# A change to a kernel

A Trainium2 kernel in raw Bass. Each change is traced through the code before it is run; then its result is given, and at the end why.

## The inputs

From the reference program:

~~~python
kernel_name = 'mk_adaln_ffn_d1_seqx_r4_e3015e'
_drawn_inputs = setup_inputs
def setup_inputs(seed: int=0):
    np.random.seed(seed)
    _w = jnp.asarray
    def _rec_inputs():
        import jax
        import jax.numpy as jnp
        _rk = jax.random.key(seed)
        x = -7.109e-05 + 0.9999 * jax.random.normal(jax.random.fold_in(_rk, 1), (64, 64, 1024), jnp.float32)
        _lenS = 64 - jax.random.randint(jax.random.fold_in(_rk, 7), (64,), 0, max(1, 64 // 4) + 1, jnp.int32)
        _lenS2 = 64 - jax.random.randint(jax.random.fold_in(_rk, 8), (64,), 0, max(1, 64 // 4) + 1, jnp.int32)
        itok_B_0_15 = jax.random.randint(jax.random.fold_in(_rk, 11), (64,), 0, 16, jnp.int32)
        return (x, itok_B_0_15)
    x, itok_B_0_15 = _rec_inputs()
    def _L0_cond_setup():
        import jax, jax.numpy as jnp
        import numpy as np
        NUM_CONDITIONS = 16
        IN_CH = 64
        OUT_CH = 64
        B = 64
        T = 1024
        key = jax.random.key(seed)
        k_x, k_w, k_c = jax.random.split(key, 3)
        x = jax.random.normal(k_x, (B, IN_CH, T), dtype=jnp.float32)
        bound = float(np.sqrt(6.0 / IN_CH))
        weights = jax.random.uniform(k_w, (NUM_CONDITIONS, IN_CH, OUT_CH), dtype=jnp.float32, minval=-bound, maxval=bound)
        condition = jax.random.randint(k_c, (B,), 0, NUM_CONDITIONS, dtype=jnp.int64)
        return {'x': x, 'weights': weights, 'condition': condition}
    _L0_cond_all = _L0_cond_setup()
    _L0_cond_in = {k: v for k, v in _L0_cond_all.items() if k in ('weights',)}
    del _L0_cond_all
    def _L0_ffn_setup():
        import jax, jax.numpy as jnp
        import numpy as np
        B, S, D_IN, D_OUT = (2, 512, 1024, 1024)
        E, K, R = (8, 2, 16)
        SCALING = 32.0 / 16.0
        key = jax.random.key(seed)
        ks = jax.random.split(key, 6)
        x = jax.random.normal(ks[0], (B, S, D_IN), dtype=jnp.float32)
        gate_w = jax.random.normal(ks[1], (E, D_IN), dtype=jnp.float32) * 0.02
        base_w = jax.random.normal(ks[2], (D_OUT, D_IN), dtype=jnp.float32) * 0.02
        base_b = jax.random.normal(ks[3], (D_OUT,), dtype=jnp.float32) * 0.02
        lora_A = jax.random.normal(ks[4], (E, R, D_IN), dtype=jnp.float32) * 0.02
        lora_B = jax.random.normal(ks[5], (E, D_OUT, R), dtype=jnp.float32) * 0.02
        return {'x': x, 'gate_w': gate_w, 'base_w': base_w, 'base_b': base_b, 'lora_A': lora_A, 'lora_B': lora_B}
    _L0_ffn_all = _L0_ffn_setup()
    _L0_ffn_in = {k: v for k, v in _L0_ffn_all.items() if k in ('gate_w', 'base_w', 'base_b', 'lora_A', 'lora_B')}
    del _L0_ffn_all
    return {'x': x, 'itok_B_0_15': itok_B_0_15, 'L0_cond_weights': _L0_cond_in['weights'], 'L0_ffn_gate_w': _L0_ffn_in['gate_w'], 'L0_ffn_base_w': _L0_ffn_in['base_w'], 'L0_ffn_base_b': _L0_ffn_in['base_b'], 'L0_ffn_lora_A': _L0_ffn_in['lora_A'], 'L0_ffn_lora_B': _L0_ffn_in['lora_B']}
def setup_inputs(seed=0):
    import zlib
    import numpy as np
    out = dict(_drawn_inputs(seed))
    spreads = {}
    factors = {'L0_ffn_base_b': 4.057}
    for name, (base, spread) in spreads.items():
        noise = np.random.default_rng([zlib.crc32(name.encode()), seed]).standard_normal(out[name].shape)
        drawn = base * np.exp(spread * noise) if base else spread * noise
        out[name] = jnp.asarray(drawn.astype(out[name].dtype))
    for name, factor in factors.items():
        out[name] = (out[name] * factor).astype(out[name].dtype)
    return out
~~~

## The kernel

This version passes the check below. Parts that the changes do not touch are left out, as marked.

~~~python
from contextlib import ExitStack
import concourse.bass as bass
from concourse import mybir
ALU = mybir.AluOpType
ACT = mybir.ActivationFunctionType
F32 = mybir.dt.float32
F32R = mybir.dt.float32r
I32 = mybir.dt.int32
AX_X = mybir.AxisListType.X
P = 128
TOP_K = 2
SCALING = 32.0 / 16.0
BW = 384
SQ = 32
QUARTERS = P // SQ
B11, B21, B22, T1, T2, T3, T4 = range(7)
S1, S2, S3, S4 = range(4)
def adaln_ffn_kernel(
    nc: bass.Bass,
    x: bass.AP,
    x_first: bass.AP,
    condition: bass.AP,
    cond_w: bass.AP,
    w_plain: bass.AP,
    w_quads: bass.AP,
    lora_b: bass.AP,
    base_b: bass.AP,
    out: bass.AP,
    scratch: bass.AP,
    y_scratch: bass.AP,
):
    B, CH, T = x.shape
    O = out.shape[2]
    ER = lora_b.shape[0]
    KT, _, NP = w_plain.shape
    TAIL = O - 2 * BW
    NE = NP - TAIL - ER
    RANK = ER // NE
    CONDITIONS = cond_w.shape[1] // CH
    PAIRS = B * CH // P
# ... lines 41 to 47 stand in the diff
    RANKS = (TAIL, TAIL + ER)
    GATES = (TAIL + ER, NP)
    C11, C12, C21, C22 = 2, 3, 4, 5
    x_pairs = x.rearrange("(n two) c t -> n (two c) t", two=2)
    x_first_pairs = x_first.rearrange("(n two) c t -> n (two c) t", two=2)
    out_pairs = out.rearrange("(n two) c o -> n (two c) o", two=2)
    with ExitStack() as ctx:
        room = {}
        def sb(name, shape, dt):
            room[name] = (nc.sbuf_base + 31) // 32 * 32
            return ctx.enter_context(nc.sbuf_tensor(name, shape, dt))
        def over(name, shape, place, skip=0):
            return nc.alloc_sbuf_tensor_at(name, shape, F32, offset=room[place] + skip)
        def sem(name):
            return ctx.enter_context(nc.semaphore(name))
        t_hi = sb("t_hi", [P, 7, HALF_K, BW], F32R)
        t_lo = sb("t_lo", [P, 7, HALF_K, BW], F32R)
        r_hi = sb("r_hi", [P, KT, PITCH], F32R)[:, :, 0:NP]
        r_lo = sb("r_lo", [P, KT, PITCH], F32R)[:, :, 0:NP]
        lb_hi = sb("lb_hi", [P, O], F32R)
        lb_lo = sb("lb_lo", [P, O], F32R)
        bias = sb("bias", [P, O], F32)
        cw_parts = sb("cw_parts", [P, 2, cond_w.shape[1]], F32R)
        cond_sb = sb("cond_sb", [1, B], I32)
        earlier = sb("earlier", [P, NE, NE], F32)
# ... lines 73 to 79 stand in the diff
        y_lo = sb("y_lo", [P, 2, KT, P], F32R)
        s_hi = sb("s_hi", [P, 4, HALF_K, P], F32R)
        s_lo = sb("s_lo", [P, 4, HALF_K, P], F32R)
        logits_sb = sb("logits_sb", [P, 2, NE], F32)
        top = sb("top", [P, 2], F32)
        below = sb("below", [P, 2, NE], F32)
        exps = sb("exps", [P, 2, NE], F32)
        greater = sb("greater", [P, 2, NE, NE], F32)
        ties = sb("ties", [P, 2, NE, NE], F32)
        rank = sb("rank", [P, 2, NE], F32)
        chosen = sb("chosen", [P, 2, NE], F32)
# ... lines 91 to 96 stand in the diff
        lowT_lo = sb("lowT_lo", [P, 2, P], F32R)
        t_raw = over("t_raw", [P, 7, HALF_K, BW], "t_lo")
        r_raw = over("r_raw", [P, KT, PITCH], "r_lo")[:, :, 0:NP]
        lb_raw = over("lb_raw", [P, O], "lb_lo")
        cw = over("cw", [P, cond_w.shape[1]], "cw_parts", 4 * cond_w.shape[1])
# ... lines 102 to 107 stand in the diff
        b12_hi = s_hi[:, 0:3, :, :].rearrange("p a k m -> p (a k m)").rearrange("p (k n) -> p k n", n=BW)
        b12_lo = s_lo[:, 0:3, :, :].rearrange("p a k m -> p (a k m)").rearrange("p (k n) -> p k n", n=BW)
        raw_11 = t_raw[:, T1, :, :]
        raw_12 = t_raw[:, T3, :, :]
        raw_22 = t_raw[:, T2, :, :]
# ... lines 113 to 116 left out
        r_in = [sem(f"r_in{k}") for k in range(KT)]
        quad_in = [sem(f"quad_in{i}") for i in range(4)]
        lb_in = sem("lb_in")
        bias_in = sem("bias_in")
        x_in = [sem(f"x_in{i}") for i in range(SLOTS)]
# ... lines 122 to 128 stand in the diff
        consts_ready = sem("consts_ready")
        cw_hi_ready = sem("cw_hi_ready")
        cw_ready = sem("cw_ready")
        r_hi_ready = sem("r_hi_ready")
        r_ready = sem("r_ready")
# ... lines 134 to 138 left out
        lb_hi_ready = sem("lb_hi_ready")
        lb_ready = sem("lb_ready")
        first_mixed = sem("first_mixed")
        x_hi_ready = sem("x_hi_ready")
        x_split = sem("x_split")
# ... lines 144 to 150 stand in the diff
        y_ready = sem("y_ready")
        s_sum = sem("s_sum")
        s_hi_ready = sem("s_hi_ready")
        s_ready = sem("s_ready")
        prod_done = sem("prod_done")
# ... lines 156 to 178 left out
        bias_added = sem("bias_added")
        res_ready = sem("res_ready")
        def turned_half(i, h):
            return y_turned[:, i, :, h * HALF_K:(h + 1) * HALF_K, :].rearrange("p g k m -> p k g m")
        def first_out(c, h):
            return mixed[:, h, :] if c == 0 else acc[:, C11 + h, :]
        def in_groups(part):
# ... lines 186 to 191 stand in the diff
        WARM = 12
        MOVES = QUARTERS
        CW_HALVES = (slice(0, CONDITIONS * CH // 2), slice(CONDITIONS * CH // 2, CONDITIONS * CH))
        @block.sync
        def _(sp):
            def load_x(j, c):
                sp.dma_start(x_sb[:, slot(c), :], x_pairs[6 * j + c]).then_inc(x_in[slot(c)], 16)
            def load_quad(i, room):
                sp.dma_start(room, w_quads[i]).then_inc(quad_in[i], 16)
            sp.dma_start(cond_sb[:, :], condition).then_inc(cond_in, 16)
            sp.dma_start(first_x[:, 0, :], x_first_pairs[0]).then_inc(first_in[0], 16)
            for k in range(KT):
                sp.dma_start(r_raw[:, k, :], w_plain[k]).then_inc(r_in[k], 16)
                if k == 3:
                    sp.dma_start(first_x[:, 1, :], x_first_pairs[1]).then_inc(first_in[1], 16)
# ... lines 207 to 212 left out
            sp.dma_start(lb_raw[:, :], lora_b).then_inc(lb_in, 16)
            sp.dma_start(bias[:, :], base_b.partition_broadcast(P)).then_inc(bias_in, 16)
            sp.wait_ge(first_mixed, 4)
            load_x(0, 0)
            load_x(0, 1)
            def store(j, u, i):
                s = 3 * j + u
# ... lines 220 to 233 stand in the diff
            def step(j, u, ahead=True, load=True):
                s = 3 * j + u
                if u > 0:
                    for i in range(2):
                        store(j, u - 1, i)
                if ahead:
                    move(j, u, 0)
                if load:
                    for i in range(2 if u > 0 else 1):
                        if u > 0:
                            sp.wait_ge(stored[i], 16 * s)
                        load_x(j, 2 * u + 4 + i)
                if ahead:
# ... lines 247 to 252 left out
            with sp.Fori(0, LOOPS) as j:
# ... lines 254 to 258 left out
            step(0, LAST, ahead=False, load=False)
            store(0, LAST, 0)
            for n, cols in enumerate((slice(BW, O), slice(0, BW))):
                sp.wait_ge(res_ready, 2 * LAST + 2 + n)
                sp.dma_start(out_pairs[2 * LAST + 1, :, cols], x_sb[:, slot(2 * LAST + 1), cols]).then_inc(stored[1], 16)
            for i in range(2):
                sp.wait_ge(stored[i], 16 * (STEPS + i))
        @block.gpsimd
        def _(pool):
            nc.gpsimd.memset(zeros, 0.0).then_inc(zeros_ready, 1)
            nc.gpsimd.memset(w_pair, 0.0).then_inc(w_zero, 1)
            nc.gpsimd.memset(earlier[:, :, :], 0.0).then_inc(ident_zero, 1)
            pool.wait_ge(ident_zero, 1)
            for e in range(1, NE):
                nc.gpsimd.memset(earlier[:, e, 0:e], 1.0).then_inc(consts_ready, 1)
# ... lines 274 to 290 stand in the diff
            pool.wait_ge(cond_in, 16)
            lower = [pool.value_load(cond_sb[0:1, 2 * c:2 * c + 1], min_val=0, max_val=CONDITIONS - 1)
                     for c in range(2)]
            pool.wait_ge(cw_in, 16)
            pool.wait_ge(w_zero, 1)
            for c in range(2):
# ... lines 297 to 325 stand in the diff
                        pool.wait_ge(y_ready, 10)
                if ahead:
                    add_bias(j, u + 1, 0)
                    add_bias(j, u + 1, 1)
            step(0, 0)
# ... lines 331 to 337 left out
            step(0, LAST - 1, split=False)
        @block.scalar
        def _(act):
            act.dma_start(cw[:, :], cond_w).then_inc(cw_in, 16)
            def r_high(k):
                act.wait_ge(r_in[k], 16)
                nc.scalar.copy(r_hi[:, k, :], r_raw[:, k, :]).then_inc(r_hi_ready, 1)
            def quad_high(i, high, whole):
                act.wait_ge(quad_in[i], 16)
                nc.scalar.copy(high, whole).then_inc(quad_hi_ready, 1)
            def t_high(n, a):
                act.wait_ge(t_sum, n)
                nc.scalar.copy(t_hi[:, a, :, :], t_raw[:, a, :, :]).then_inc(t_hi_ready, 1)
            def y_high_first(c, h):
# ... lines 352 to 371 stand in the diff
            def turn_low_out(j, u):
                s = 3 * j + u
                act.wait_ge(squares_ready, s + 1)
                act.dma_start(scratch, low_turns[:, :, :, :].rearrange("p g n m -> p (g n m)")) \
                    .then_inc(squares_out, 16)
            def turn_low_in(j, u):
                s = 3 * j + u
                act.wait_ge(squares_out, 16 * s + 16)
                squares = scratch.rearrange("(q a) (g c) -> g a q c", q=QUARTERS, g=QUARTERS)
                for g in range(QUARTERS):
                    act.dma_start(low_turns[g * SQ:(g + 1) * SQ, :, :, :].rearrange("a q n m -> a q (n m)"),
                                 squares[g]).then_inc(lowT_in, 16)
            def lowT_high(j, u):
                s = 3 * j + u
                act.wait_ge(lowT_in, 64 * s + 64)
                if u > 0:
                    act.wait_ge(lora_done, 2 * s)
                nc.scalar.copy(lowT_hi[:, :, :].rearrange("p n (q m) -> p q n m", m=SQ), low_turns[:, :, :, :]) \
                    .then_inc(lowT_hi_ready, 1)
            def y_high(j, u, i, h):
                s = 3 * j + u
                act.wait_ge(turned, 4 * s + 2 * i + h + 1)
                act.wait_ge(prod_done, 7 * s + ((5, 7), (3, 7), (2, 4))[min(u, 2)][i])
                nc.scalar.copy(in_groups(y_hi[:, i, h * HALF_K:(h + 1) * HALF_K, :]), turned_half(i, h)) \
                    .then_inc(y_hi_ready, 1)
            def s_high(j, u):
                s = 3 * j + u
                for a in range(4):
                    act.wait_ge(s_sum, 4 * (s - 2) + a + 1)
                    nc.scalar.copy(s_hi[:, a, :, :], s_raw[:, a, :, :]).then_inc(s_hi_ready, 1)
# ... lines 402 to 406 left out
                r_high(k)
            for i, cols in enumerate(CW_HALVES):
                act.wait_ge(cw_in, 16)
                nc.scalar.copy(cw_parts[:, 0, cols], cw[:, cols]).then_inc(cw_hi_ready, 1)
            y_high_first(1, 0)
# ... lines 412 to 460 stand in the diff
                    y_high(j, u, 1, 1)
            step(0, 1)
            step(0, 2)
            with act.Fori(0, LOOPS) as j:
# ... lines 465 to 468 left out
            step(0, LAST - 1, split=False)
            step(0, LAST, ahead=False, split=False)
        @block.vector
        def _(dve):
            def r_low(k):
                dve.wait_ge(r_hi_ready, k + 1)
                nc.vector.tensor_tensor(r_lo[:, k, :], r_raw[:, k, :], r_hi[:, k, :].bitcast(F32),
                                        ALU.subtract).then_inc(r_ready, 1)
            def y_low_first(c, h):
                dve.wait_ge(y_hi_ready, 2 * c + h + 1)
                ks = slice(h * HALF_K, (h + 1) * HALF_K)
                nc.vector.tensor_tensor(y_lo[:, c, ks, :], first_out(c, h).rearrange("p (k m) -> p k m", m=P),
                                        y_hi[:, c, ks, :].bitcast(F32), ALU.subtract).then_inc(y_ready, 1)
            def quad_low(i, low_part, whole, high):
                dve.wait_ge(quad_hi_ready, i + 1)
                nc.vector.tensor_tensor(low_part, whole, high.bitcast(F32), ALU.subtract).then_inc(quad_ready, 1)
            def t_add(n, a, one, other):
                dve.wait_ge(quad_ready, 4)
                if n > 1:
                    dve.wait_ge(t_sum, n - 1)
                nc.vector.tensor_tensor(t_raw[:, a, :, :], one, other, ALU.subtract).then_inc(t_sum, 1)
            def t_low(n, a):
# ... lines 491 to 500 stand in the diff
                if u > 1:
                    dve.wait_ge(s_sum, 4 * (s - 1))
                elif u == 1:
                    dve.wait_ge(y_ready, 8)
                for h in range(2):
                    ks = slice(h * HALF_K, (h + 1) * HALF_K)
                    nc.vector.transpose(y_turned[:, i, :, ks, :], y_moved[:, :, ks, :]).then_inc(turned, 1)
            def y_low(j, u, i, h):
                dve.wait_ge(y_hi_ready, 12 * j + 4 * u + 4 + 2 * i + h + 1)
                ks = slice(h * HALF_K, (h + 1) * HALF_K)
                nc.vector.tensor_tensor(in_groups(y_lo[:, i, ks, :]), turned_half(i, h),
                                        in_groups(y_hi[:, i, ks, :].bitcast(F32)), ALU.subtract).then_inc(y_ready, 1)
            def make_sums(j, u):
                s = 3 * j + u
                dve.wait_ge(turned, 4 * s)
                dve.wait_ge(prod_done, 7 * s)
                n = 4 * (s - 2)
                nc.vector.tensor_tensor(in_groups(s_raw[:, S1, :, :]), turned_half(1, 0), turned_half(1, 1), ALU.add) \
                    .then_inc(s_sum, 1)
                dve.wait_ge(s_sum, n + 1)
                nc.vector.tensor_tensor(in_groups(s_raw[:, S2, :, :]), in_groups(s_raw[:, S1, :, :]), turned_half(0, 0),
                                        ALU.subtract).then_inc(s_sum, 1)
                nc.vector.tensor_tensor(in_groups(s_raw[:, S3, :, :]), turned_half(0, 0), turned_half(1, 0),
                                        ALU.subtract).then_inc(s_sum, 1)
                dve.wait_ge(s_sum, n + 2)
                nc.vector.tensor_tensor(in_groups(s_raw[:, S4, :, :]), turned_half(0, 1), in_groups(s_raw[:, S2, :, :]),
                                        ALU.subtract).then_inc(s_sum, 1)
            def s_low(j, u, a):
# ... lines 529 to 531 left out
                nc.vector.tensor_tensor(s_lo[:, a, :, :], s_raw[:, a, :, :], s_hi[:, a, :, :].bitcast(F32),
                                        ALU.subtract).then_inc(s_ready, 1)
            def rank_gates(j, u):
# ... lines 535 to 544 left out
                nc.vector.tensor_tensor(below[:, :, :], logits_sb[:, :, :],
                                        top[:, :].unsqueeze(2).broadcast_to([P, 2, NE]), ALU.subtract) \
# ... lines 547 to 553 left out
                nc.vector.tensor_tensor(greater[:, :, :, :], greater[:, :, :, :], ties[:, :, :, :], ALU.add) \
# ... lines 555 to 579 left out
            def lowT_low(j, u):
                dve.wait_ge(lowT_hi_ready, 3 * j + u + 1)
                nc.vector.tensor_tensor(lowT_lo[:, :, :].rearrange("p n (q m) -> p q n m", m=SQ), low_turns[:, :, :, :],
                                        lowT_hi[:, :, :].bitcast(F32).rearrange("p n (q m) -> p q n m", m=SQ),
                                        ALU.subtract).then_inc(lowT_ready, 1)
            def take(j, u, n, product, pair, lo, hi):
                s = 3 * j + u
                dve.wait_ge(prod_done, 7 * s + product)
                dve.wait_ge(bias_added, 2 * s + pair + 1)
                if n == 3:
                    dve.wait_ge(taken, 4 * (s - 2) + 2)
                part = x_sb[:, slot(2 * u + pair), lo:hi].rearrange("p (b m) -> p b m", m=BW)
                whole = acc[:, C22:C22 + 1, 0:BW].broadcast_to([P, (hi - lo) // BW, BW])
                nc.vector.tensor_tensor(part, whole, part, ALU.add).then_inc(taken, 1)
            def finish_tails(j, u):
                s = 3 * j + u
                dve.wait_ge(plain_lora_done, s + 1)
                dve.wait_ge(bias_added, 2 * s + 2)
                part = x_sb[:, slot(2 * u):slot(2 * u) + 2, 2 * BW:O]
                nc.vector.tensor_tensor(part, acc[:, 0:2, 0:TAIL], part, ALU.add).then_inc(tails_added, 1)
            def finish_pair(j, u, i):
                s = 3 * j + u
                dve.wait_ge(lora_done, 2 * s + i + 1)
                if u > 1:
                    dve.wait_ge(taken, 4 * (s - 2) + (4, 3)[i])
                else:
                    dve.wait_ge(bias_added, 2 * s + i + 1)
                part = x_sb[:, slot(2 * u + i), 0:2 * BW].rearrange("p (b m) -> p b m", b=2)
                nc.vector.tensor_tensor(part, acc[:, C11 + 2 * i:C11 + 2 * i + 2, 0:BW], part, ALU.add) \
                    .then_inc(res_ready, 1)
# ... lines 610 to 614 left out
            for c in range(2):
                nc.vector.tensor_copy(w_pair[CH:P, c, CH:P], cw[CH:P, bass.ds(upper[c] * CH, CH)]) \
# ... lines 617 to 626 left out
            y_low_first(1, 1)
            quad_low(0, t_lo[:, B11, :, :], raw_11, t_hi[:, B11, :, :])
            for i, cols in enumerate(CW_HALVES):
                dve.wait_ge(cw_hi_ready, i + 1)
# ... lines 631 to 654 stand in the diff
            t_add(1, T1, raw_12, raw_11)
            def sums_step(j, u):
                t_add(2, T3, raw_22, raw_12)
# ... lines 658 to 664 stand in the diff
                turn(j, u, 0)
                y_low(j, u, 0, 0)
# ... lines 667 to 673 stand in the diff
                finish_pair(j, u, 0)
                finish_pair(j, u, 1)
            def step(j, u, ahead=True, split=True):
                make_sums(j, u)
                for a in (S2, S3, S4, S1):
                    s_low(j, u, a)
# ... lines 680 to 712 stand in the diff
            with dve.Fori(0, LOOPS) as j:
                for u in (3, 4, 5):
                    step(j, u)
            step(0, LAST - 3)
            step(0, LAST - 2)
            step(0, LAST - 1, split=False)
            step(0, LAST, ahead=False, split=False)
            take(0, LAST, 3, 6, 0, BW, 2 * BW)
            finish_pair(0, LAST, 0)
            for n, (bank, cols) in enumerate(((C22, slice(BW, 2 * BW)), (C21, slice(0, BW)))):
                dve.wait_ge(lora_done, 2 * LAST + 2 + n)
                part = x_sb[:, slot(2 * LAST + 1), cols]
                nc.vector.tensor_tensor(part, acc[:, bank, 0:BW], part, ALU.add) \
                    .then_inc(res_ready, 1)
        @block.tensor
        def _(pe):
            def plain(i, k, product, last=2):
                y_part, w_part = ((y_hi, r_hi), (y_hi, r_lo), (y_lo, r_hi))[product]
                return nc.tensor.matmul(acc[:, i, 0:NP], y_part[:, i, k, :], w_part[:, k, :],
                                        start=(k == 0 and product == 0), stop=(k == KT - 1 and product == last))
            def multiply(bank, left, right, first=True, ks=range(HALF_K)):
                left_hi, left_lo = left
                right_hi, right_lo = right
                for k in ks:
                    for n, (l, r) in enumerate(((left_hi, right_hi), (left_hi, right_lo), (left_lo, right_hi))):
                        done = nc.tensor.matmul(acc[:, bank, 0:BW], l[:, k, :], r[:, k, :],
# ... lines 739 to 741 left out
            def half(i, h):
                ks = slice(h * HALF_K, (h + 1) * HALF_K)
# ... lines 744 to 747 left out
                return t_hi[:, a, :, :], t_lo[:, a, :, :]
            def mix_first(c, h):
                x_blocks = first_x[:, c, :].rearrange("p (k m) -> p k m", m=P)
                for k in range(HALF_K):
# ... lines 752 to 768 stand in the diff
                                            start=False, stop=(n == 2), skip_group_check=True)
                return last
            def plain_pair(j, u, i):
                s = 3 * j + u
# ... lines 773 to 780 left out
            def plain_experts():
                experts(0, 0, 2 * BW, O)
                experts(1, 1, 2 * BW, O).then_inc(plain_lora_done, 1)
            def first_step():
                for k in range(KT):
# ... lines 786 to 788 left out
                    plain(0, k, 0, last=1)
                    if k % HALF_K == 0:
                        pe.wait_ge(y_ready, k // HALF_K + 1)
                    plain(0, k, 2, last=1)
# ... lines 793 to 798 left out
                    if k > 0:
                        pe.wait_ge(r_ready, k)
                        plain(0, k - 1, 1, last=1)
                pe.wait_ge(r_ready, KT)
                plain(0, KT - 1, 1, last=1)
                for k in range(KT):
                    if k % HALF_K == 0:
                        pe.wait_ge(y_ready, 2 + k // HALF_K + 1)
                    for product in range(3):
                        done = plain(1, k, product)
                done.then_inc(plain_done, 1)
# ... lines 810 to 825 stand in the diff
                all_experts()
# ... lines 827 to 841 stand in the diff
                pe.wait_ge(lowT_ready, s + 1)
                all_experts()
            def all_experts():
                plain_experts()
                for i in range(2):
                    experts(i, C11 + 2 * i, 0, BW)
                    experts(i, C11 + 2 * i + 1, BW, 2 * BW).then_inc(lora_done, 1)
            def step(j, u, ahead=True):
# ... lines 850 to 862 stand in the diff
                    pe.wait_ge(t_ready, 2)
                multiply(C22, summed(S2), factor(T2), first=False).then_inc(prod_done, 1)
# ... lines 865 to 870 stand in the diff
                pe.wait_ge(s_ready, 4 * (s - 2) + 2)
                pe.wait_ge(taken, 4 * (s - 2) + 2)
                multiply(C22, summed(S3), factor(T3), first=False).then_inc(prod_done, 1)
                pe.wait_ge(s_ready, 4 * (s - 2) + 3)
# ... lines 875 to 879 left out
                multiply(C22, summed(S1), factor(T1)).then_inc(prod_done, 1)
                pe.wait_ge(lowT_ready, s + 1)
                plain_experts()
                experts(0, C11, 0, BW)
                experts(0, C12, BW, 2 * BW).then_inc(lora_done, 1)
                experts(1, C21, 0, BW)
                pe.wait_ge(taken, 4 * (s - 1))
                experts(1, C22, BW, 2 * BW).then_inc(lora_done, 1)
            def last_products(j, u):
# ... lines 889 to 894 left out
                multiply(C21, half(1, 1), factor(T4), ks=range(HALF_K // 2))
                pe.wait_ge(lowT_ready, s + 1)
                plain_experts()
                experts(0, C11, 0, BW)
                pe.wait_ge(s_ready, 4 * (s - 1))
                pe.wait_ge(taken, 4 * (s - 2) + 3)
                multiply(C22, summed(S1), factor(T1)).then_inc(prod_done, 1)
                experts(0, C12, BW, 2 * BW).then_inc(lora_done, 1)
                experts(1, C21, 0, BW)
                pe.wait_ge(taken, 4 * (s - 1))
                experts(1, C22, BW, 2 * BW).then_inc(lora_done, 1)
                multiply(C21, half(1, 1), factor(T4), first=False, ks=range(HALF_K // 2, HALF_K)).then_inc(lora_done, 1)
            pe.wait_ge(zeros_ready, 1)
            for _ in range(WARM):
                nc.tensor.matmul(acc[:, 1, 0:P], zeros, zeros, start=True, stop=True)
# ... lines 910 to 923 left out
            step(0, LAST, ahead=False)
def kernel(**inputs):
# ... lines 926 to 929 left out
    B, CH, T = x.shape
# ... lines 931 to 935 left out
    KT = T // P
    w = np.concatenate([base_w, lora_a.reshape(E * R, T), np.asarray(inputs["L0_ffn_gate_w"])]).T
    w = w.reshape(QUARTERS, KT, SQ, -1).transpose(1, 0, 2, 3).reshape(KT, P, -1)
    quads = [w[rows, :, cols].transpose(1, 0, 2).reshape(P, -1)
             for rows, cols in ((slice(0, KT // 2), slice(0, BW)), (slice(KT // 2, KT), slice(0, BW)),
                                (slice(KT // 2, KT), slice(BW, 2 * BW)), (slice(0, KT // 2), slice(BW, 2 * BW)))]
    arrays = {
        "x": x,
        "x_first": np.ascontiguousarray(x[0:4].reshape(4, CH, QUARTERS, KT, SQ).transpose(0, 1, 3, 2, 4)).reshape(4, CH, T),
        "condition": np.ascontiguousarray(inputs["itok_B_0_15"]).reshape(1, -1),
        "cond_w": np.ascontiguousarray(np.concatenate([cond_cols, cond_cols])),
        "w_plain": np.ascontiguousarray(w[:, :, 2 * BW:]),
# ... lines 948 to 957 left out
    y_scratch = nc.dram_tensor("y_scratch", (2, P, x.shape[2]), mybir.dt.float32, kind="Internal").ap()
    adaln_ffn_kernel(nc, *args, out, scratch, y_scratch)
    r = run_bass_kernel_spmd(nc, [{f"in_{name}": a for name, a in arrays.items()}], core_ids=[0])
    return r.results[0]["out"]
~~~

## The check

Each version is built for the chip and then run in the instruction-level simulator with its race detector on. The run must end, and the outputs must be finite and agree with the reference within bounds. A version can fail by a data race, a semaphore race, a deadlock, NaN or inf, wrong values, a read of memory that it has not written, or a refusal by the build. The simulator fills memory that was never written with NaN and refuses most reads of bytes that still belong to an earlier tile.

## Change 1, to the kernel above

~~~diff
--- before.py
+++ after.py
@@ -41,7 +41,7 @@
     STEPS = PAIRS // 2
     HALF_K = KT // 2
     RUN = KT * SQ
-    PITCH = 448
+    PITCH = 416
     SLOTS = 6
     assert cond_w.shape[0] == P
     assert 2 * CH == P and ER == P and T == KT * P and T == 2 * 512 and (STEPS - 7) % 3 == 0 and O == T
@@ -73,7 +73,7 @@
         x_sb = sb("x_sb", [P, SLOTS, T], F32)
         x_parts = sb("x_parts", [P, 2, T], F32R)
         w_sel = sb("w_sel", [P, 2, 2, P], F32R)
-        y_whole = sb("y_whole", [P, T], F32)
+        y_whole = sb("y_whole", [P, 2, T], F32)
         y_moved = sb("y_moved", [P, QUARTERS, KT, SQ], F32)
         y_turned = sb("y_turned", [P, 2, QUARTERS, KT, SQ], F32)
         y_hi = sb("y_hi", [P, 2, KT, P], F32R)
@@ -91,6 +91,7 @@
         sum_exps = sb("sum_exps", [P, 2], F32)
         scale = sb("scale", [P, 2], F32)
         gate = sb("gate", [P, 2, NE], F32)
+        token_sb = sb("token", [P, 1], F32)
         low = sb("low", [P, 2, ER], F32)
         low_turns = sb("low_turns", [P, QUARTERS, 2, SQ], F32)
         lowT_hi = sb("lowT_hi", [P, 2, P], F32R)
@@ -102,6 +103,7 @@
         s_raw = over("s_raw", [P, 4, HALF_K, P], "s_lo")
         acc = ctx.enter_context(nc.psum_tensor("acc", [P, 6, 512], F32))
         mixed = ctx.enter_context(nc.psum_tensor("mixed", [P, 2, 512], F32))
+        token = token_sb[:, :]
         w_pair = y_moved[:, 0, :, :].rearrange("p k m -> p (k m)").rearrange("p (c d) -> p c d", d=P)
         zeros = y_moved[:, 1, 0:QUARTERS, :].rearrange("p k m -> p (k m)")
         first_x = x_sb
@@ -122,7 +124,6 @@
         stored = [sem(f"stored{i}") for i in range(2)]
         zeros_ready = sem("zeros_ready")
         w_zero = sem("w_zero")
-        sel_zero = sem("sel_zero")
         first_lower = sem("first_lower")
         first_upper = sem("first_upper")
         ident_zero = sem("ident_zero")
@@ -144,7 +145,9 @@
         sel_ready = sem("sel_ready")
         mix_done = sem("mix_done")
         y_copied = sem("y_copied")
-        y_out = [sem(f"y_out{h}") for h in range(2)]
+        y_out = [sem(f"y_out{b}") for b in range(2)]
+        y_sum = sem("y_sum")
+        token_ready = sem("token_ready")
         moved = [sem(f"moved{i}") for i in range(2)]
         turned = sem("turned")
         y_hi_ready = sem("y_hi_ready")
@@ -186,6 +189,8 @@
             return part.rearrange("p k (g m) -> p k g m", m=SQ)
         def slot(c):
             return c % SLOTS
+        def batch(b):
+            return slice(b * CH, (b + 1) * CH)
         block = ctx.enter_context(nc.Block())
         LOOPS = (STEPS - 7) // 3
         LAST = STEPS - 1
@@ -220,14 +225,12 @@
                 sp.wait_ge(res_ready, 2 * s + i + 1)
                 sp.dma_start(out_pairs[2 * s + i], x_sb[:, slot(2 * u + i), :]).then_inc(stored[i], 16)
             def move(j, u, i):
-                s = 3 * j + u
-                for h in range(2):
-                    sp.wait_ge(y_copied, 4 * s + 2 * i + h + 1)
-                    half = slice(h * (T // 2), (h + 1) * (T // 2))
-                    sp.dma_start(y_scratch[i, :, half], y_whole[:, half]).then_inc(y_out[h], 16)
+                n = 6 * j + 2 * u + i
+                for b in range(2):
+                    sp.wait_ge(y_copied, 4 * n + 2 * b + 2)
+                    sp.dma_start(y_scratch[i, batch(b), :], y_whole[0:CH, b, :]).then_inc(y_out[b], 16)
+                sp.wait_ge(y_sum, 32 * (n + 1))
                 for q in range(QUARTERS):
-                    if q % 2 == 0:
-                        sp.wait_ge(y_out[q // 2], 16 * (2 * s + i + 1))
                     sp.dma_start(y_moved[q * SQ:(q + 1) * SQ, :, :, :].rearrange("m g k a -> m g (k a)"),
                                  y_scratch[i].rearrange("(g m) (q r) -> q m g r", g=QUARTERS, q=QUARTERS)[q]) \
                         .then_inc(moved[i], 16)
@@ -274,17 +277,26 @@
             def select(j, u, i):
                 n = 6 * j + 2 * u + i
                 if u > 0 or i >= 2:
-                    pool.wait_ge(mix_done, 2 * n - 2)
+                    pool.wait_ge(mix_done, 4 * n - 4)
                 for b in range(2):
                     cond = pool.value_load(cond_sb[0:1, bass.ds(2 * n + b + 4, 1)], min_val=0, max_val=CONDITIONS - 1)
-                    half = slice(b * CH, (b + 1) * CH)
-                    nc.gpsimd.tensor_copy(w_sel[half, i % 2, :, half], cw_parts[half, :, bass.ds(cond * CH, CH)]) \
-                        .then_inc(sel_ready, 1)
-                pool.wait_ge(sel_ready, 2 * n + 2)
+                    nc.gpsimd.tensor_copy(w_sel[:, i % 2, b, :].rearrange("p (h d) -> p h d", h=2),
+                                          cw_parts[:, :, bass.ds(cond * CH, CH)]).then_inc(sel_ready, 1)
+            def sum_parts(j, u, i):
+                n = 6 * j + 2 * u + i
+                for b in range(2):
+                    pool.wait_ge(y_out[b], 16 * (n + 1))
+                    if b == 1 and (u > 0 or i > 0):
+                        pool.wait_ge(turned, 2 * n)
+                    if u > 0 or i > 0 or b > 0:
+                        pool.wait_ge(token_ready, 2 * n + b)
+                    nc.gpsimd.tensor_tensor(token, bias[:, 0:1], bias[:, 1:2], ALU.add).then_inc(token_ready, 1)
+                    pool.dma_start(y_scratch[i, batch(b), :], y_whole[CH:P, b, :], accum_op=ALU.add) \
+                        .then_inc(y_sum, 16)
             def add_bias(j, u, i):
                 s, c = 3 * j + u, 2 * u + i
                 if c >= 2:
-                    pool.wait_ge(mix_done, 4 * s)
+                    pool.wait_ge(mix_done, 8 * s)
                 pool.wait_ge(x_in[slot(c)], 16 * (j + c // SLOTS + 1))
                 nc.gpsimd.tensor_tensor(x_sb[:, slot(c), :], x_sb[:, slot(c), :], bias[:, :], ALU.add) \
                     .then_inc(bias_added, 1)
@@ -297,29 +309,28 @@
                 nc.gpsimd.tensor_copy(w_pair[0:CH, c, 0:CH], cw[0:CH, bass.ds(lower[c] * CH, CH)]) \
                     .then_inc(first_lower, 1)
             pool.wait_ge(first_lower, 2)
-            for i in range(2):
-                for h in range(2):
-                    nc.gpsimd.tensor_copy(w_sel[:, i, h, :], zeros).then_inc(sel_zero, 1)
             pool.wait_ge(cw_ready, 2)
-            pool.wait_ge(sel_zero, 4)
             select(0, 0, 0)
             select(0, 0, 1)
             pool.wait_ge(bias_in, 16)
             def step(j, u, ahead=True, split=True):
                 if u == 0:
+                    sum_parts(0, 0, 0)
                     pool.wait_ge(lb_ready, 1)
                     add_bias(0, 0, 0)
                     add_bias(0, 0, 1)
-                    pool.wait_ge(bias_added, 2)
                     select(0, 0, 2)
+                    sum_parts(0, 0, 1)
                     pool.wait_ge(lowT_ready, 1)
                 else:
                     s = 3 * j + u
-                    pool.wait_ge(bias_added, 2 * s + 2)
                     if ahead:
                         select(j, u, 1)
+                        sum_parts(j, u, 0)
                     if split:
                         select(j, u, 2)
+                    if ahead:
+                        sum_parts(j, u, 1)
                     if u > 1:
                         pool.wait_ge(taken, 4 * (s - 2) + 3)
                     else:
@@ -352,20 +363,20 @@
                 act.wait_ge(first_mixed, 2 * c + h + 1)
                 nc.scalar.copy(y_hi[:, c, h * HALF_K:(h + 1) * HALF_K, :],
                                first_out(c, h).rearrange("p (k m) -> p k m", m=P)).then_inc(y_hi_ready, 1)
-            def x_high(j, u, i):
+            def x_high(j, u, i, b):
                 n, c = 6 * j + 2 * u + i, 2 + 2 * u + i
                 act.wait_ge(x_in[slot(c)], 16 * (j + c // SLOTS + 1))
                 if u > 0 or i >= 1:
-                    act.wait_ge(mix_done, 2 * n)
-                nc.scalar.copy(x_parts[:, 0, :], x_sb[:, slot(c), :]).then_inc(x_hi_ready, 1)
-            def y_copy(j, u, i):
-                s = 3 * j + u
+                    act.wait_ge(mix_done, 4 * n + 2 * b - 2)
+                nc.scalar.copy(x_parts[batch(b), b, :], x_sb[batch(b), slot(c), :]).then_inc(x_hi_ready, 1)
+            def y_copy(j, u, i, b):
+                n = 6 * j + 2 * u + i
+                if u > 0 or i > 0:
+                    act.wait_ge(y_sum, 32 * n)
+                    act.wait_ge(turned, 2 * n - 1)
                 for h in range(2):
-                    act.wait_ge(mix_done, 4 * s + 2 * i + h + 1)
-                    if u > 0 or i > 0:
-                        act.wait_ge(y_out[h], 16 * (2 * s + i))
-                        act.wait_ge(turned, 4 * s + 2 * i)
-                    nc.scalar.copy(y_whole[:, h * (T // 2):(h + 1) * (T // 2)], mixed[:, h, :]).then_inc(y_copied, 1)
+                    act.wait_ge(mix_done, 4 * n + 2 * b + h + 1)
+                    nc.scalar.copy(y_whole[:, b, h * (T // 2):(h + 1) * (T // 2)], mixed[:, h, :]).then_inc(y_copied, 1)
             def gate_exp(j, u):
                 act.wait_ge(below_ready, 3 * j + u + 1)
                 nc.scalar.activation(exps[:, :, :], below[:, :, :], ACT.Exp).then_inc(exp_ready, 1)
@@ -412,49 +423,62 @@
             y_high_first(1, 1)
             quad_high(0, t_hi[:, B11, :, :], raw_11)
             quad_high(1, t_hi[:, B21, :, :], raw_21)
-            x_high(0, 0, 0)
+            x_high(0, 0, 0, 0)
+            x_high(0, 0, 0, 1)
             quad_high(2, t_hi[:, B22, :, :], raw_22)
             quad_high(3, b12_hi, raw_12)
             gate_exp(0, 0)
             act.wait_ge(lb_in, 16)
             nc.scalar.copy(lb_hi[:, :], lb_raw[:, :]).then_inc(lb_hi_ready, 1)
-            y_copy(0, 0, 0)
-            x_high(0, 0, 1)
+            y_copy(0, 0, 0, 0)
+            x_high(0, 0, 1, 0)
+            y_copy(0, 0, 0, 1)
+            x_high(0, 0, 1, 1)
             turn_low_out(0, 0)
             turn_low_in(0, 0)
-            y_copy(0, 0, 1)
+            y_copy(0, 0, 1, 0)
+            y_copy(0, 0, 1, 1)
+            lowT_high(0, 0)
+            x_high(0, 0, 2, 0)
+            x_high(0, 0, 2, 1)
             y_high(0, 0, 0, 0)
             y_high(0, 0, 0, 1)
-            lowT_high(0, 0)
-            x_high(0, 0, 2)
             y_high(0, 0, 1, 0)
             y_high(0, 0, 1, 1)
             def step(j, u, ahead=True, split=True):
                 if u > 1:
                     s_high(j, u)
                 if ahead:
-                    y_copy(j, u, 0)
-                    x_high(j, u, 1)
+                    y_copy(j, u, 0, 0)
+                    x_high(j, u, 1, 0)
                 if u == 1:
                     t_high(1, T1)
                     t_high(2, T3)
+                if ahead:
+                    y_copy(j, u, 0, 1)
                 gate_exp(j, u)
+                if ahead:
+                    x_high(j, u, 1, 1)
                 if u == 1:
                     t_high(3, T2)
                     turn_low_out(j, u)
                     turn_low_in(j, u)
                     t_high(4, T4)
                 if ahead:
-                    y_copy(j, u, 1)
+                    y_copy(j, u, 1, 0)
                 if u != 1:
                     turn_low_out(j, u)
+                if split:
+                    x_high(j, u, 2, 0)
+                if ahead:
+                    y_copy(j, u, 1, 1)
+                if split:
+                    x_high(j, u, 2, 1)
+                if u != 1:
+                    turn_low_in(j, u)
                 if ahead:
                     y_high(j, u, 0, 0)
                     y_high(j, u, 0, 1)
-                if u != 1:
-                    turn_low_in(j, u)
-                if split:
-                    x_high(j, u, 2)
                 lowT_high(j, u)
                 if ahead:
                     y_high(j, u, 1, 0)
@@ -491,10 +515,10 @@
                 dve.wait_ge(t_hi_ready, n)
                 nc.vector.tensor_tensor(t_lo[:, a, :, :], t_raw[:, a, :, :], t_hi[:, a, :, :].bitcast(F32),
                                         ALU.subtract).then_inc(t_ready, 1)
-            def x_low(j, u, i):
-                dve.wait_ge(x_hi_ready, 6 * j + 2 * u + i + 1)
-                nc.vector.tensor_tensor(x_parts[:, 1, :], x_sb[:, slot(2 + 2 * u + i), :],
-                                        x_parts[:, 0, :].bitcast(F32), ALU.subtract).then_inc(x_split, 1)
+            def x_low(j, u, i, b):
+                dve.wait_ge(x_hi_ready, 12 * j + 4 * u + 2 * i + b + 1)
+                nc.vector.tensor_tensor(x_parts[batch(1 - b), b, :], x_sb[batch(b), slot(2 + 2 * u + i), :],
+                                        x_parts[batch(b), b, :].bitcast(F32), ALU.subtract).then_inc(x_split, 1)
             def turn(j, u, i):
                 s = 3 * j + u
                 dve.wait_ge(moved[i], 16 * MOVES * (s + 1))
@@ -631,24 +655,27 @@
                 nc.vector.tensor_tensor(cw_parts[:, 1, cols], cw[:, cols],
                                         cw_parts[:, 0, cols].bitcast(F32), ALU.subtract).then_inc(cw_ready, 1)
             quad_low(1, t_lo[:, B21, :, :], raw_21, t_hi[:, B21, :, :])
-            x_low(0, 0, 0)
+            x_low(0, 0, 0, 0)
+            x_low(0, 0, 0, 1)
             quad_low(2, t_lo[:, B22, :, :], raw_22, t_hi[:, B22, :, :])
             dve.wait_ge(consts_ready, NE - 1)
             rank_gates(0, 0)
             apply_gates(0, 0)
             quad_low(3, b12_lo, raw_12, b12_hi)
-            x_low(0, 0, 1)
+            x_low(0, 0, 1, 0)
+            x_low(0, 0, 1, 1)
             dve.wait_ge(lb_hi_ready, 1)
             nc.vector.tensor_tensor(lb_lo[:, :], lb_raw[:, :], lb_hi[:, :].bitcast(F32), ALU.subtract) \
                 .then_inc(lb_ready, 1)
             turn(0, 0, 0)
+            lowT_low(0, 0)
+            x_low(0, 0, 2, 0)
+            x_low(0, 0, 2, 1)
             y_low(0, 0, 0, 0)
             y_low(0, 0, 0, 1)
-            lowT_low(0, 0)
             finish_tails(0, 0)
             finish_pair(0, 0, 0)
             finish_pair(0, 0, 1)
-            x_low(0, 0, 2)
             turn(0, 0, 1)
             y_low(0, 0, 1, 0)
             y_low(0, 0, 1, 1)
@@ -658,7 +685,8 @@
                 t_add(3, T2, raw_22, t_raw[:, T1, :, :])
                 rank_gates(j, u)
                 apply_gates(j, u)
-                x_low(j, u, 1)
+                x_low(j, u, 1, 0)
+                x_low(j, u, 1, 1)
                 t_low(2, T3)
                 t_add(4, T4, raw_21, t_raw[:, T2, :, :])
                 t_low(3, T2)
@@ -667,7 +695,8 @@
                 y_low(j, u, 0, 1)
                 lowT_low(j, u)
                 finish_tails(j, u)
-                x_low(j, u, 2)
+                x_low(j, u, 2, 0)
+                x_low(j, u, 2, 1)
                 turn(j, u, 1)
                 y_low(j, u, 1, 0)
                 y_low(j, u, 1, 1)
@@ -680,33 +709,36 @@
                 if u == 2:
                     t_low(4, T4)
                 if ahead:
-                    x_low(j, u, 1)
+                    x_low(j, u, 1, 0)
                 rank_gates(j, u)
                 take(j, u, 0, 1, 0, 0, BW)
+                if ahead:
+                    x_low(j, u, 1, 1)
                 apply_gates(j, u)
+                if u == 2:
+                    t_low(1, T1)
+                take(j, u, 1, 3, 0, BW, 2 * BW)
+                if split:
+                    x_low(j, u, 2, 0)
                 if ahead:
                     turn(j, u, 0)
+                    take(j, u, 2, 5, 1, 0, 2 * BW)
+                if split:
+                    x_low(j, u, 2, 1)
+                if ahead:
                     y_low(j, u, 0, 0)
                     y_low(j, u, 0, 1)
-                take(j, u, 1, 3, 0, BW, 2 * BW)
-                if u == 2:
-                    t_low(1, T1)
-                if split:
-                    x_low(j, u, 2)
-                if ahead:
-                    take(j, u, 2, 5, 1, 0, 2 * BW)
                     lowT_low(j, u)
+                    take(j, u, 3, 7, 0, BW, 2 * BW)
                 else:
                     lowT_low(j, u)
                     take(j, u, 2, 5, 1, 0, 2 * BW)
+                finish_tails(j, u)
                 if ahead:
                     turn(j, u, 1)
-                    take(j, u, 3, 7, 0, BW, 2 * BW)
-                finish_tails(j, u)
-                if ahead:
+                    finish_pair(j, u, 0)
                     y_low(j, u, 1, 0)
                     y_low(j, u, 1, 1)
-                    finish_pair(j, u, 0)
                     finish_pair(j, u, 1)
             sums_step(0, 1)
             step(0, 2)
@@ -752,17 +784,15 @@
                     last = nc.tensor.matmul(first_out(c, h)[:, k * P:(k + 1) * P], x_blocks[:, h * HALF_K + k, :],
                                             w_pair[:, c, :], start=True, stop=True)
                 last.then_inc(first_mixed, 1)
-            def mix(j, u, i):
+            def mix(j, u, i, b):
                 n = 6 * j + 2 * u + i
-                pe.wait_ge(x_split, n + 1)
-                pe.wait_ge(sel_ready, 2 * n + 2)
+                pe.wait_ge(x_split, 2 * n + b + 1)
+                pe.wait_ge(sel_ready, 2 * n + b + 1)
                 for h in range(2):
-                    if u > 0 or i > 0:
-                        pe.wait_ge(y_copied, 2 * (n - 1) + h + 1)
-                    for m, (w_part, x_part) in enumerate(((0, 0), (1, 0), (0, 1))):
-                        last = nc.tensor.matmul(mixed[:, h, :], w_sel[:, i, w_part, :],
-                                                x_parts[:, x_part, h * 512:(h + 1) * 512], start=(m == 0), stop=(m == 2))
-                    last.then_inc(mix_done, 1)
+                    if u > 0 or i > 0 or b > 0:
+                        pe.wait_ge(y_copied, 4 * n + 2 * b + h - 1)
+                    nc.tensor.matmul(mixed[:, h, :], w_sel[:, i, b, :], x_parts[:, b, h * 512:(h + 1) * 512],
+                                     start=True, stop=True).then_inc(mix_done, 1)
             def experts(i, bank, lo, hi):
                 for n, (low_part, lb_part) in enumerate(((lowT_hi, lb_hi), (lowT_hi, lb_lo), (lowT_lo, lb_hi))):
                     last = nc.tensor.matmul(acc[:, bank, 0:hi - lo], low_part[:, i, :], lb_part[:, lo:hi],
@@ -810,16 +840,18 @@
                 pe.wait_ge(quad_ready, 1)
                 multiply(C11, half(0, 0), factor(B11))
                 multiply(C21, half(1, 0), factor(B11)).then_inc(prod_done, 1)
-                mix(0, 0, 0)
+                mix(0, 0, 0, 0)
                 pe.wait_ge(quad_ready, 2)
                 multiply(C11, half(0, 1), factor(B21), first=False).then_inc(prod_done, 1)
+                mix(0, 0, 0, 1)
                 multiply(C21, half(1, 1), factor(B21), first=False).then_inc(prod_done, 1)
                 pe.wait_ge(quad_ready, 3)
                 multiply(C12, half(0, 1), factor(B22)).then_inc(prod_done, 1)
-                mix(0, 0, 1)
                 pe.wait_ge(quad_ready, 4)
                 multiply(C12, half(0, 0), (b12_hi, b12_lo), first=False).then_inc(prod_done, 1)
+                mix(0, 0, 1, 0)
                 multiply(C22, half(1, 1), factor(B22)).then_inc(prod_done, 1)
+                mix(0, 0, 1, 1)
                 multiply(C22, half(1, 0), (b12_hi, b12_lo), first=False).then_inc(prod_done, 1)
                 pe.wait_ge(lb_ready, 1)
                 pe.wait_ge(lowT_ready, 1)
@@ -827,15 +859,17 @@
             def plain_step(j, u):
                 s = 3 * j + u
                 plain_pair(j, u, 0)
-                mix(j, u, 0)
+                mix(j, u, 0, 0)
                 plain_pair(j, u, 1).then_inc(plain_done, 1)
+                mix(j, u, 0, 1)
                 pe.wait_ge(res_ready, 2 * s)
                 multiply(C11, half(0, 0), factor(B11))
                 multiply(C11, half(0, 1), factor(B21), first=False).then_inc(prod_done, 1)
                 multiply(C12, half(0, 1), factor(B22)).then_inc(prod_done, 1)
                 multiply(C12, half(0, 0), (b12_hi, b12_lo), first=False).then_inc(prod_done, 1)
-                mix(j, u, 1)
+                mix(j, u, 1, 0)
                 multiply(C21, half(1, 0), factor(B11)).then_inc(prod_done, 1)
+                mix(j, u, 1, 1)
                 multiply(C21, half(1, 1), factor(B21), first=False).then_inc(prod_done, 1)
                 multiply(C22, half(1, 1), factor(B22)).then_inc(prod_done, 1)
                 multiply(C22, half(1, 0), (b12_hi, b12_lo), first=False).then_inc(prod_done, 1)
@@ -850,13 +884,15 @@
                 s = 3 * j + u
                 plain_pair(j, u, 0)
                 if ahead:
-                    mix(j, u, 0)
+                    mix(j, u, 0, 0)
                 plain_pair(j, u, 1).then_inc(plain_done, 1)
+                if ahead:
+                    mix(j, u, 0, 1)
                 pe.wait_ge(res_ready, 2 * s)
                 multiply(C22, half(0, 0), factor(B11)).then_inc(prod_done, 1)
                 multiply(C11, half(0, 1), factor(B21)).then_inc(prod_done, 1)
                 if ahead:
-                    mix(j, u, 1)
+                    mix(j, u, 1, 0)
                 pe.wait_ge(s_ready, 4 * (s - 2) + 1)
                 pe.wait_ge(taken, 4 * (s - 2) + 1)
                 if u == 2:
@@ -865,6 +901,7 @@
                 if not ahead:
                     last_products(j, u)
                     return
+                mix(j, u, 1, 1)
                 if u == 2:
                     pe.wait_ge(t_ready, 3)
                 multiply(C21, half(1, 1), factor(T4)).then_inc(prod_done, 1)
~~~

### Trace

1. What each hunk touches, in the diff's order.
   - `PITCH` goes 448 to 416 (r_hi, r_lo).
   - `y_whole` becomes [P, 2, T].
   - `token_sb` and its view `token` are new, written by Pool.
   - `sel_zero` is dropped. `y_out` is now per batch. `y_sum` and `token_ready` are new, and `batch(b)` is a partition half.
   - `move` stores y_whole[0:64, b], then waits for `y_sum`.
   - `select` fills all of w_sel[:, i%2, b]. `sum_parts` is new, and `add_bias` waits 8s.
   - Pool's `step` gains the sums and loses the `bias_added` and zeroing waits.
   - ScalarE `x_high` and `y_copy` take b, and their order changes.
   - VectorE `x_low` takes b and writes the other partition half. The order of `turn`, `take` and `x_low` changes.
   - TensorE `mix` takes b, with one matmul per bank half. The mixes are placed anew in the three step bodies.

2. Space, in bytes per partition.
   - t_hi and t_lo take 86016; r_hi and r_lo take 2·8·416·4 = 26624; lb 8192; bias 4096; cw_parts 8192.
   - cond_sb and earlier take 512; x_sb 24576; x_parts 8192; w_sel 2048; y_whole 8192; y_moved 4096; y_turned 8192; y_hi and y_lo 16384; s_hi and s_lo 16384.
   - The running sum is 221696. Gate buffers add about 1.5 KiB and the low buffers 4096, giving about 227.3 thousand bytes.
   - The active 224 KiB is 229376. The passing version already holds about 225.2 thousand bytes, above 208 KiB, so its scratch setting must be in unprinted lines. The total stays under 229376. What Pool's new DMA needs for descriptors is not visible.
   - NP = 256 + 128 + 8 = 392, which fits in 416.

3. Does the new mix compute the same product? x_parts[:, b] holds the high part in batch(b) and the low part in batch(1-b). cond_w is stacked twice, so both halves of `cw_parts` hold the same weights. Output rows 0:64 are W_hi·(x_hi+x_lo) and rows 64:128 are W_lo·(x_hi+x_lo). Adding the two halves restores y. Every byte of w_sel is written by `select`, so dropping the zeros leaves nothing unwritten.

4. Operands. `x_low` reads both inputs from batch(b), the same start quadrant, and only its output sits in the other half. The accumulating DMA is issued from Pool, where the Trainium skill's DMA page puts accumulation. It moves fp32 from SBUF to DRAM.

5. Is w_sel or x_parts overwritten early? `select` for n waits for mix_done 4n-4, which is the end of mix n-2. `x_high` waits for 4n+2b-2: for n=1, b=0 that is 2, the end of mix(0,0,0,0); for n=1, b=1 it is 4. `add_bias` for chunks 2s and 2s+1 needs mixes up to n=2s-1, which is 8s. These counts close.

6. Scratch and y_moved. The accumulate waits for `y_out[b]` at 16(n+1), and no second store on that semaphore can be in flight because `y_copy` waits for `y_sum` at 32n. Before the loads into y_moved, `y_sum` at 32(n+1) includes the b=1 accumulate, issued after `turned` reached 2n. So the old contents have been read. The token's own writes are serialised by `token_ready` at 2n+b, and bias was awaited earlier.

7. Step 0 order. `y_copy(0,0,1,0)` has n=1 and waits for y_sum 32 and turned 1. Pool runs `sum_parts(0,0,0)` first. VectorE reaches `turn(0,0,0)` after `x_low(0,0,1,1)`, whose `x_high` precedes this copy on ScalarE. `x_low(0,0,2,0)` comes after the turn. This trip proceeds, leaving turned at 4 after both turns.

8. Step (0,1). VectorE runs `sums_step`: the two `x_low(j,u,1,b)` calls, `t_low`, then `turn(j, u, 0)`, and only later `x_low(j, u, 2, 0)`. ScalarE's `y_copy(0,1,1,0)` has n=3 and needs turned 5. That turn is not behind any `x_high` that follows the copy. The trip proceeds and turned ends at 8.

9. Step (0,2), s=2. Is the same order kept in the general step?
   - ScalarE runs `y_copy(j, u, 1, 0)`, then `turn_low_out(j, u)`, then `x_high(j, u, 2, 0)`. The copy has n = 4+1 = 5 and executes `act.wait_ge(turned, 2 * n - 1)`, which is turned ≥ 9.
   - `turn` adds two per call. The four calls for n=0..3 give 8, and the ninth increment is the first half of `turn(0,2,0)`.
   - VectorE runs `take(j, u, 1, 3, ...)`, then `if split: x_low(j, u, 2, 0)`, and only then `if ahead: turn(j, u, 0)`.
   - `x_low(0,2,2,0)` waits for x_hi_ready ≥ 0+8+4+0+1 = 13.
   - ScalarE's x_high calls so far: six in the prologue (n=0,1,2), four in step 1 (n=3,4), and two in step 2 before the copy (n=5). That is 12. The thirteenth is `x_high(0,2,2,0)`, behind the blocked copy.

10. Can either wait be met elsewhere? `turned` is incremented only in `turn`, and `x_hi_ready` only in `x_high`, as printed. VectorE and ScalarE are strict FIFO, and each block issues in program order, so neither can run past its wait. `split` and `ahead` are both true for step(0,2), since only the two final steps pass False. The cycle is therefore ScalarE copy → VectorE turn → VectorE x_low → ScalarE x_high → ScalarE copy.

11. Was this closed before? The old copy needed turned 4s+2i = 4s+2, and the old VectorE step put `turn(j, u, 0)` before `x_low(j, u, 2)`. Moving the low split above the turn opens the cycle.

12. Remaining waits. TensorE's `mix(j,u,1,1)` needs y_copied 4n+1 = 21, which is the first half of the blocked copy, so TensorE stops too. `sum_parts(0,2,0)` can still complete, as turned 8 meets its 2n = 8, but it releases nothing in the cycle.

13. Weighing. The arithmetic, buffer reuse and token counts hold. The cycle in step (0,2) is met on every schedule, before any output of that step. The unseen scratch arrangement for Pool's DMA could give a build refusal instead, but no printed line shows one. The forecast is that the engines stop waiting on each other in the third step.

Verdict before the run: it deadlocks (chance of passing: 3 in 100).

### Result

The version deadlocked.

~~~text
DeadlockException: Deadlock detected!
simulate(): machine quiescent with 34 timeline(s) still parked — deadlock:
  core 0 I-143: parked on SemWait { wait: SyncWait { sync_type: semaphore, id: 148, ant_name: Some("y_copied"), wait_mode: sem_ge_imm, wait_value: Some(22), wait_reg: None }, receive_overhead_ns: 0 }
  core 0 I-1740: parked on SemWait { wait: SyncWait { sync_type: semaphore, id: 155, ant_name: Some("turned"), wait_mode: sem_ge_imm, wait_value: Some(9), wait_reg: None }, receive_overhead_ns: 4 }
  core 0 I-2738: parked on SemWait { wait: SyncWait { sync_type: semaphore, id: 144, ant_name: Some("x_hi_ready"), wait_mode: sem_ge_imm, wait_value: Some(13), wait_reg: None }, receive_overhead_ns: 7 }
  core 0 I-4110: parked on SemWait { wait: SyncWait { sync_type: semaphore, id: 148, ant_name: Some("y_copied"), wait_mode: sem_ge_imm, wait_value: Some(21), wait_reg: None }, receive_overhead_ns: 29 }
[cut]
~~~

## Trying a fix

Step 9 found it: ScalarE is parked on `turned` 9, VectorE on `x_hi_ready` 13; TensorE's `y_copied` 21 and SP's 22 follow; the rest is cut. `turn(j, u, 0)` must precede `x_low(j, u, 2, 0)`, the order `sums_step` and the prologue already have.

~~~diff
--- before.py
+++ after.py
@@ -719,8 +719,9 @@
                     t_low(1, T1)
                 take(j, u, 1, 3, 0, BW, 2 * BW)
+                if ahead:
+                    turn(j, u, 0)
                 if split:
                     x_low(j, u, 2, 0)
                 if ahead:
-                    turn(j, u, 0)
                     take(j, u, 2, 5, 1, 0, 2 * BW)
                 if split:
~~~

In step (0,2) `turn(j, u, 0)` needs only the move of n=4, whose copies precede the blocked copy on ScalarE. It gives `turned` 9 and 10, so the copy and `x_high(0,2,2,0)` follow. `take(j, u, 2, ...)` stays behind the turn, as `mix(j, u, 1, 1)` requires. No count or byte changes. The remaining risk is a race around the accumulating DMA that the deadlock hid, or a wait in a left-out line. Chance of passing: 80 in 100.

The patched version passed the check.

The run confirms the order repair: with `turn(j, u, 0)` ahead of `x_low(j, u, 2, 0)` the check passes, in the simulator and not on a chip. It cures the cycle and gives up only that pair's new order on VectorE. The forecast's "needs only the move of n=4" is false: `turn` also waits for `s_sum` at 4 * (s - 1), already met. Issuing `x_high(j, u, 2, 0)` before `y_copy(j, u, 1, 0)` is an untested alternative.

## Why change 1 failed

On strictly in-order engines, an increment that a wait needs must not stand behind another engine's wait that itself depends on work after the first wait. The rule comes from the code's wait counts and the strict FIFO of ScalarE and VectorE that the Trainium skill's PSUM page states. Before the change the copy also needed the current turn, but `turn(j, u, 0)` preceded `x_low(j, u, 2)`. A chip would hang too (not run).

The trace in hindsight. The forecast was right, and steps 9 and 10 decided it; the message and the passing patched version bear them out. Step 12's `y_copied` count is confirmed as well. Step 2's doubt about the build is settled: the version was built and reached the simulator. That step rested on left-out lines for the scratch setting. The pass covers the try's remaining risk, a race around the accumulating DMA, in the simulator only. Step 6 did not ask what guards the reuse of `y_scratch[i]`: `y_copy` for n+2 waits for `turned` 2n+3, which comes after the turn that waited for the loads of n. Step 1 has two slips that do not bear on the result: `mixed[:, h, :]` is a whole bank of 512 fp32 values, not a bank half, and the dropped zeroing wait stood before Pool's `step`, not in it.

To carry over. When work is reordered on in-order engines or waits are rewritten to new counts, list each engine's order for the first general trip and check that no increment awaited stands behind another engine's wait that depends, directly or through further engines, on work after the first wait. Compare that order with the prologue's, which may close where the general trip does not.
